# Longer loop bodies in the projection and split stages, and a reordered bias preparation that loads each bias row once

A Trainium2 kernel in raw Bass, reviewed for correctness before it was run.

## The reference

~~~python
import numpy as np
import jax
import jax.numpy as jnp
def _softmax(x, axis=-1):
    return jax.nn.softmax(x, axis=axis)
def _gelu(x):
    return jax.nn.gelu(x, approximate=True)
def _silu(x):
    return jax.nn.silu(x)
def _sigmoid(x):
    return jax.nn.sigmoid(x)
def _layernorm(x, axis=-1, eps=1e-5):
    m = jnp.mean(x, axis=axis, keepdims=True)
    v = jnp.var(x, axis=axis, keepdims=True)
    return (x - m) / jnp.sqrt(v + eps)
def _scatter_add(tgt, idx, src, axis=0):
    return tgt.at[idx].add(src)
def _segment_sum(src, seg, n):
    return jax.ops.segment_sum(src, seg, n)
kernel_name = 'mk_adj_resnorm_d1_adj_256_c81e37'
def setup_inputs(seed: int = 0):
    np.random.seed(seed)
    _w = jnp.asarray
    def _rec_inputs():
        import jax
        import jax.numpy as jnp
        _gk = jax.random.key(seed)
        x = -0.0005207 + 1.001 * jax.random.normal(jax.random.fold_in(_gk, 1), (8192, 256), jnp.float32)
        _a = jax.random.bernoulli(jax.random.fold_in(_gk, 2), 0.000976562, (8192, 8192))
        _a = jnp.logical_or(_a, jnp.swapaxes(_a, -1, -2))
        _a = jnp.logical_or(_a, jnp.eye(8192, dtype=bool))
        adj = _a.astype(jnp.int32)
        return x, adj
    x, adj = _rec_inputs()
    def _L0_gnn_setup():
        import jax, jax.numpy as jnp
        import numpy as np
        N = 8192
        F_IN = 256
        F_OUT = 256
        S = 128
        D_INNER = 512
        def _ln(x, g, b, eps=1e-05):
            m = x.mean(-1, keepdims=True)
            v = ((x - m) ** 2).mean(-1, keepdims=True)
            return (x - m) / jnp.sqrt(v + eps) * g + b
        key = jax.random.key(seed)
        ks = jax.random.split(key, 20)
        s = 0.05
        d = {}
        d['h'] = jax.random.normal(ks[0], (N, F_IN), dtype=jnp.float32)
        d['adj'] = jax.random.randint(ks[1], (N, N), 0, 2, dtype=jnp.int32)
        d['W'] = jax.random.normal(ks[2], (F_IN, F_OUT), dtype=jnp.float32) * s
        d['a_src'] = jax.random.normal(ks[3], (F_OUT, 1), dtype=jnp.float32) * s
        d['a_dst'] = jax.random.normal(ks[4], (F_OUT, 1), dtype=jnp.float32) * s
        d['W_bcdt'] = jax.random.normal(ks[5], (F_OUT, 3 * S), dtype=jnp.float32) * s
        d['b_bcdt'] = jnp.zeros((3 * S,), jnp.float32)
        d['abp_w'] = jax.random.normal(ks[6], (S, F_OUT), dtype=jnp.float32) * s
        d['abp_b'] = jnp.zeros((F_OUT,), jnp.float32)
        d['cp_w'] = jax.random.normal(ks[7], (S, 1), dtype=jnp.float32) * s
        d['cp_b'] = jnp.zeros((1,), jnp.float32)
        d['W_hz'] = jax.random.normal(ks[8], (F_OUT, 2 * D_INNER), dtype=jnp.float32) * s
        d['b_hz'] = jnp.zeros((2 * D_INNER,), jnp.float32)
        d['out_w'] = jax.random.normal(ks[9], (D_INNER, F_OUT), dtype=jnp.float32) * s
        d['out_b'] = jnp.zeros((F_OUT,), jnp.float32)
        d['fe1_w'] = jax.random.normal(ks[10], (F_OUT, D_INNER), dtype=jnp.float32) * s
        d['fe1_b'] = jnp.zeros((D_INNER,), jnp.float32)
        d['fe_ln_g'] = jnp.ones((D_INNER,), jnp.float32)
        d['fe_ln_b'] = jnp.zeros((D_INNER,), jnp.float32)
        d['fe2_w'] = jax.random.normal(ks[11], (D_INNER, F_OUT), dtype=jnp.float32) * s
        d['fe2_b'] = jnp.zeros((F_OUT,), jnp.float32)
        d['A'] = jax.random.uniform(ks[12], (S,), minval=1.0, maxval=64.0, dtype=jnp.float32)
        d['D'] = jnp.ones((1,), jnp.float32)
        d['g1_w'] = jax.random.normal(ks[13], (2 * F_OUT, 2 * F_OUT), dtype=jnp.float32) * s
        d['g1_b'] = jnp.zeros((2 * F_OUT,), jnp.float32)
        d['g_ln_g'] = jnp.ones((2 * F_OUT,), jnp.float32)
        d['g_ln_b'] = jnp.zeros((2 * F_OUT,), jnp.float32)
        d['g2_w'] = jax.random.normal(ks[14], (2 * F_OUT, F_OUT), dtype=jnp.float32) * s
        d['g2_b'] = jnp.zeros((F_OUT,), jnp.float32)
        d['ln_g'] = jnp.ones((F_OUT,), jnp.float32)
        d['ln_b'] = jnp.zeros((F_OUT,), jnp.float32)
        return d
    _L0_gnn_all = _L0_gnn_setup()
    _L0_gnn_in = {k: v for k, v in _L0_gnn_all.items() if k in ('W', 'a_src', 'a_dst', 'W_bcdt', 'b_bcdt', 'abp_w', 'abp_b', 'cp_w', 'cp_b', 'W_hz', 'b_hz', 'out_w', 'out_b', 'fe1_w', 'fe1_b', 'fe_ln_g', 'fe_ln_b', 'fe2_w', 'fe2_b', 'A', 'D', 'g1_w', 'g1_b', 'g_ln_g', 'g_ln_b', 'g2_w', 'g2_b', 'ln_g', 'ln_b', )}
    del _L0_gnn_all
    return {
        "x": x,
        "adj": adj,
        "L0_gnn_W": _L0_gnn_in["W"],
        "L0_gnn_a_src": _L0_gnn_in["a_src"],
        "L0_gnn_a_dst": _L0_gnn_in["a_dst"],
        "L0_gnn_W_bcdt": _L0_gnn_in["W_bcdt"],
        "L0_gnn_b_bcdt": _L0_gnn_in["b_bcdt"],
        "L0_gnn_abp_w": _L0_gnn_in["abp_w"],
        "L0_gnn_abp_b": _L0_gnn_in["abp_b"],
        "L0_gnn_cp_w": _L0_gnn_in["cp_w"],
        "L0_gnn_cp_b": _L0_gnn_in["cp_b"],
        "L0_gnn_W_hz": _L0_gnn_in["W_hz"],
        "L0_gnn_b_hz": _L0_gnn_in["b_hz"],
        "L0_gnn_out_w": _L0_gnn_in["out_w"],
        "L0_gnn_out_b": _L0_gnn_in["out_b"],
        "L0_gnn_fe1_w": _L0_gnn_in["fe1_w"],
        "L0_gnn_fe1_b": _L0_gnn_in["fe1_b"],
        "L0_gnn_fe_ln_g": _L0_gnn_in["fe_ln_g"],
        "L0_gnn_fe_ln_b": _L0_gnn_in["fe_ln_b"],
        "L0_gnn_fe2_w": _L0_gnn_in["fe2_w"],
        "L0_gnn_fe2_b": _L0_gnn_in["fe2_b"],
        "L0_gnn_A": _L0_gnn_in["A"],
        "L0_gnn_D": _L0_gnn_in["D"],
        "L0_gnn_g1_w": _L0_gnn_in["g1_w"],
        "L0_gnn_g1_b": _L0_gnn_in["g1_b"],
        "L0_gnn_g_ln_g": _L0_gnn_in["g_ln_g"],
        "L0_gnn_g_ln_b": _L0_gnn_in["g_ln_b"],
        "L0_gnn_g2_w": _L0_gnn_in["g2_w"],
        "L0_gnn_g2_b": _L0_gnn_in["g2_b"],
        "L0_gnn_ln_g": _L0_gnn_in["ln_g"],
        "L0_gnn_ln_b": _L0_gnn_in["ln_b"],
    }
def reference(x, adj, L0_gnn_W, L0_gnn_a_src, L0_gnn_a_dst, L0_gnn_W_bcdt, L0_gnn_b_bcdt, L0_gnn_abp_w, L0_gnn_abp_b, L0_gnn_cp_w, L0_gnn_cp_b, L0_gnn_W_hz, L0_gnn_b_hz, L0_gnn_out_w, L0_gnn_out_b, L0_gnn_fe1_w, L0_gnn_fe1_b, L0_gnn_fe_ln_g, L0_gnn_fe_ln_b, L0_gnn_fe2_w, L0_gnn_fe2_b, L0_gnn_A, L0_gnn_D, L0_gnn_g1_w, L0_gnn_g1_b, L0_gnn_g_ln_g, L0_gnn_g_ln_b, L0_gnn_g2_w, L0_gnn_g2_b, L0_gnn_ln_g, L0_gnn_ln_b):
    import jax
    import jax.numpy as jnp
    def _L0_gnn_ref(h, adj, W, a_src, a_dst, W_bcdt, b_bcdt, abp_w, abp_b, cp_w, cp_b, W_hz, b_hz, out_w, out_b, fe1_w, fe1_b, fe_ln_g, fe_ln_b, fe2_w, fe2_b, A, D, g1_w, g1_b, g_ln_g, g_ln_b, g2_w, g2_b, ln_g, ln_b):
        import jax, jax.numpy as jnp
        import numpy as np
        N = 8192
        F_IN = 256
        F_OUT = 256
        S = 128
        D_INNER = 512
        def _ln(x, g, b, eps=1e-05):
            m = x.mean(-1, keepdims=True)
            v = ((x - m) ** 2).mean(-1, keepdims=True)
            return (x - m) / jnp.sqrt(v + eps) * g + b
        Wh = h @ W
        e = Wh @ a_src + (Wh @ a_dst).T
        e = jnp.where(e > 0, e, 0.2 * e)
        e = jnp.where(adj > 0, e, jnp.float32(-9000000000000000.0))
        attn = jax.nn.softmax(e, axis=1)
        h_attn = attn @ Wh
        h_enh = jax.nn.silu(_ln(Wh @ fe1_w + fe1_b, fe_ln_g, fe_ln_b)) @ fe2_w + fe2_b
        BCdt = Wh @ W_bcdt + b_bcdt
        B, C, dt = jnp.split(BCdt, 3, axis=1)
        Asm = jax.nn.softmax(dt + A[None, :], axis=1)
        ab = Asm * B @ abp_w + abp_b
        hs = Wh * ab
        hz = hs @ W_hz + b_hz
        h_part, z = jnp.split(hz, 2, axis=1)
        hs = (h_part * jax.nn.silu(z) + h_part * D) @ out_w + out_b
        c_proj = C @ cp_w + cp_b
        hs = hs * (1.0 + c_proj)
        comb = jnp.concatenate([h_attn, hs], axis=1)
        g = jax.nn.sigmoid(jax.nn.silu(_ln(comb @ g1_w + g1_b, g_ln_g, g_ln_b)) @ g2_w + g2_b)
        fused = g * h_attn + (1.0 - g) * hs + h_enh
        return _ln(fused, ln_g, ln_b)
    x = _layernorm(x + _L0_gnn_ref(x, adj, L0_gnn_W, L0_gnn_a_src, L0_gnn_a_dst, L0_gnn_W_bcdt, L0_gnn_b_bcdt, L0_gnn_abp_w, L0_gnn_abp_b, L0_gnn_cp_w, L0_gnn_cp_b, L0_gnn_W_hz, L0_gnn_b_hz, L0_gnn_out_w, L0_gnn_out_b, L0_gnn_fe1_w, L0_gnn_fe1_b, L0_gnn_fe_ln_g, L0_gnn_fe_ln_b, L0_gnn_fe2_w, L0_gnn_fe2_b, L0_gnn_A, L0_gnn_D, L0_gnn_g1_w, L0_gnn_g1_b, L0_gnn_g_ln_g, L0_gnn_g_ln_b, L0_gnn_g2_w, L0_gnn_g2_b, L0_gnn_ln_g, L0_gnn_ln_b), axis=-1)
    return x
_drawn_inputs = setup_inputs
def setup_inputs(seed=0):
    import zlib
    import numpy as np
    out = dict(_drawn_inputs(seed))
    spreads = {'L0_gnn_b_bcdt': (0.0, 0.647),
     'L0_gnn_abp_b': (0.0, 0.46),
     'L0_gnn_b_hz': (0.0, 0.308),
     'L0_gnn_out_b': (0.0, 0.333),
     'L0_gnn_fe1_b': (0.0, 0.1),
     'L0_gnn_fe_ln_g': (1.0, 0.2),
     'L0_gnn_fe_ln_b': (0.0, 0.1),
     'L0_gnn_fe2_b': (0.0, 0.1),
     'L0_gnn_g1_b': (0.0, 0.418),
     'L0_gnn_g_ln_g': (1.0, 0.6),
     'L0_gnn_g_ln_b': (0.0, 2.0),
     'L0_gnn_g2_b': (0.0, 0.8),
     'L0_gnn_ln_g': (1.0, 0.2),
     'L0_gnn_ln_b': (0.0, 0.1)}
    factors = {'L0_gnn_a_src': 3.551, 'L0_gnn_abp_w': 8.0, 'L0_gnn_A': 8.0, 'L0_gnn_g1_w': 2.711}
    for name, (base, spread) in spreads.items():
        noise = np.random.default_rng([zlib.crc32(name.encode()), seed]).standard_normal(out[name].shape)
        drawn = base * np.exp(spread * noise) if base else spread * noise
        out[name] = jnp.asarray(drawn.astype(out[name].dtype))
    for name, factor in factors.items():
        out[name] = (out[name] * factor).astype(out[name].dtype)
    return out
~~~

## The kernel before

This version passed the check below.

Parts that the change does not touch are left out, as marked.

~~~python
from contextlib import ExitStack
import concourse.bass as bass
from concourse import mybir
F32 = mybir.dt.float32
F32R = mybir.dt.float32r
BF16 = mybir.dt.bfloat16
I32 = mybir.dt.int32
ALU = mybir.AluOpType
ACT = mybir.ActivationFunctionType
AX = mybir.AxisListType
RED = bass.bass_isa.ReduceOp
P = 128
SLOPE = 0.2
EPS = 1e-5
RANGE_MAX = 64.0
STRIPS = 4
ROWS = STRIPS * P
CHUNK = 4
def build(nc, x, adj, w, out):
    N, F = x.shape
    TILES = N // P
    GROUPS = N // ROWS
    FK = F // P
    FE = F + 2
    NCH = TILES // CHUNK
    with ExitStack() as ctx:
        dims = dict(N=N, F=F, TILES=TILES, GROUPS=GROUPS, FK=FK, FE=FE, NCH=NCH)
        wh_rows = nc.dram_tensor("wh_rows", [N, FE], F32, kind="Internal").ap()
        att_rows = nc.dram_tensor("att_rows", [N, FE], F32, kind="Internal").ap()
        r_row = nc.dram_tensor("r_row", [N], F32, kind="Internal").ap()
        dsh_row = nc.dram_tensor("dsh_row", [N], F32, kind="Internal").ap()
        def sb(name, shape, dt=F32):
            return ctx.enter_context(nc.sbuf_tensor(name, shape, dt))
        keep = dict(
            ident=sb("ident", [P, P]), identb=sb("identb", [P, P], BF16),
            s=sb("s_all", [P, TILES]), d=sb("d_all", [P, TILES]),
            q=sb("q_all", [P, TILES]), f=sb("f_all", [P, TILES]),
            ext=sb("ext", [P, 2]), flag=sb("flag", [P, 1], I32), whsum=sb("whsum", [P, F]),
        )
        with ExitStack() as parts:
            with nc.sbuf_tensor("wh_all", [P, TILES, FE], F32, side="right") as wh_all:
                project(nc, dims, x, w, keep, wh_all, wh_rows, r_row, dsh_row)
                g_hi, g_lo = (parts.enter_context(nc.sbuf_tensor(n, [P, TILES, FE], F32R)) for n in ("g_hi", "g_lo"))
                split_parts(nc, dims, keep, wh_all, g_hi, g_lo)
            attend(nc, dims, adj, keep, g_hi, g_lo, wh_rows, att_rows, r_row, dsh_row)
        fuse(nc, dims, x, w, keep, wh_rows, att_rows, out)
def clear(nc, sems):
    with nc.Block() as block:
        @block.sync
        def _(sp):
            for s in sems:
                sp.sem_clear(s)
def project(nc, dims, x, w, keep, wh, wh_rows, r_row, dsh_row):
    F, TILES, FK, FE = dims["F"], dims["TILES"], dims["FK"], dims["FE"]
    LOAD = 4
    BODY = 2 * LOAD
    SLOTS = 4
    STEPS = TILES // BODY
    ident, identb, s_all, d_all = keep["ident"], keep["identb"], keep["s"], keep["d"]
    q_all, f_all, ext, flag, whsum = keep["q"], keep["f"], keep["ext"], keep["flag"], keep["whsum"]
    with ExitStack() as ctx:
        def sb(name, shape, dt=F32):
            return ctx.enter_context(nc.sbuf_tensor(name, shape, dt))
        sems = []
        def sem(name):
            sems.append(ctx.enter_context(nc.semaphore(name)))
            return sems[-1]
        w_sb = sb("w_sb", [P, FK, F])
        a_bc = sb("a_bc", [P, 2, F])
        xin = sb("xin", [P, BODY, F])
        xt = sb("xt", [P, SLOTS, FK, P])
        junk = sb("junk", [P, SLOTS, 2, F])
        wsum = sb("wsum", [P, F])
        ones = sb("ones", [P, P])
        loc = sb("loc", [P, 3])
        bias = sb("bias", [P, 2])
        rarg = sb("rarg", [P, 2, TILES])
        rd = sb("rd", [P, 2, TILES])
        rdt = sb("rdt", [P, P])
        rng = sb("rng", [P, 1])
        ps_x = ctx.enter_context(nc.psum_tensor("ps_x", [P, SLOTS, 512], F32))
        ps_w = ctx.enter_context(nc.psum_tensor("ps_w", [P, SLOTS, 512], F32))
        ps_r, ps_s = ps_x[:, 0, :], ps_w[:, 0, :]
        weights_in = sem("pr_weights_in")
        x_in = [sem(f"pr_x_in{k}") for k in range(2)]
        cleared = sem("pr_cleared")
        ident_ready = sem("pr_ident_ready")
        x_turned = sem("pr_x_turned")
        xt_ready = sem("pr_xt_ready")
        wh_made = sem("pr_wh_made")
        wh_ready = sem("pr_wh_ready")
        sd_done = sem("pr_sd_done")
        sum_done = sem("pr_sum_done")
        wh_stored = sem("pr_wh_stored")
        stat = sem("pr_stat")
# ... lines 96 to 103 left out
        with nc.Block() as block:
            @block.sync
            def _(sp):
                sp.dma_start(w_sb[:, :, :], w["W"].rearrange("(k p) n -> p k n", p=P)).then_inc(weights_in, 16)
                sp.dma_start(a_bc[:, 0, :], w["a_src"].rearrange("f o -> (f o)").partition_broadcast(P)).then_inc(weights_in, 16)
                sp.dma_start(a_bc[:, 1, :], w["a_dst"].rearrange("f o -> (f o)").partition_broadcast(P)).then_inc(weights_in, 16)
                xv = x.rearrange("(b t p) f -> b p t f", t=LOAD, p=P)
                whv = wh_rows.rearrange("(b t p) f -> b p t f", t=LOAD, p=P)
                for h in range(2):
                    sp.dma_start(xin[:, h * LOAD:(h + 1) * LOAD, :], xv[h]).then_inc(x_in[h], 16)
                def store(b):
                    sp.wait_ge(wh_ready, b * LOAD + (LOAD + SLOTS))
                    sp.dma_start(whv[bass.ds(b, 1)].rearrange("b p t f -> (b p) t f"), wh[:, bass.ds(b * LOAD, LOAD), :]).then_inc(wh_stored, 16)
                with sp.Fori(1, STEPS) as i:
                    for h in range(2):
                        sp.wait_ge(x_turned, (i - 1) * BODY + (h + 1) * LOAD)
                        sp.dma_start(xin[:, h * LOAD:(h + 1) * LOAD, :], xv[bass.ds(i * 2 + h, 1)].rearrange("b p t f -> (b p) t f")).then_inc(x_in[h], 16)
                        store((i - 1) * 2 + h)
                for h in range(2):
                    store((STEPS - 1) * 2 + h)
                sp.wait_ge(wh_stored, 16 * (TILES // LOAD))
                sp.wait_ge(rdt_ready, 1)
                sp.dma_start(r_row.rearrange("(t p) -> t p", p=P), rdt[0:TILES, :]).then_inc(r_stored, 16)
                sp.dma_start(dsh_row.rearrange("(t p) -> t p", p=P), rdt[TILES:2 * TILES, :]).then_inc(r_stored, 16)
                sp.wait_ge(r_stored, 32)
            @block.gpsimd
            def _(pool):
                pool.sem_inc(sum_done, 1)
                nc.gpsimd.memset(ident[:, :], 0.0).then_inc(cleared, 1)
                nc.gpsimd.memset(identb[:, :], 0.0).then_inc(cleared, 1)
                nc.gpsimd.memset(wh[:, :, F:F + 1], 1.0).then_inc(cleared, 1)
                nc.gpsimd.memset(wh[:, :, F + 1:F + 2], 0.0).then_inc(cleared, 1)
                nc.gpsimd.memset(wsum[:, :], 0.0).then_inc(cleared, 1)
                nc.gpsimd.memset(ones[:, :], 1.0).then_inc(cleared, 1)
                pool.wait_ge(cleared, 6)
                for t in (ident, identb):
                    nc.gpsimd.affine_select(out=t[:, :], in_=t[:, :], compare_op=ALU.not_equal, fill=1.0,
                                            base=0, pattern=[[-1, P]], channel_multiplier=1).then_inc(ident_ready, 1)
                with pool.Fori(0, TILES) as t:
                    pool.wait_ge(wh_ready, t + 1 + SLOTS)
                    pool.wait_ge(sum_done, t + 1)
                    nc.gpsimd.tensor_tensor(wsum[:, :], wsum[:, :], wh[:, bass.ds(t, 1), 0:F].rearrange("p a f -> p (a f)"), ALU.add).then_inc(sum_done, 1)
                pool.wait_ge(stat, 3)
                nc.gpsimd.partition_all_reduce(ext[:, :], loc[:, 0:2], P, RED.max).then_inc(ext_ready, 1)
            @block.tensor
            def _(pe):
                pe.wait_ge(ident_ready, 2)
                pe.wait_ge(weights_in, 48)
                with pe.Fori(0, STEPS) as i:
                    def turn(k):
                        if k % LOAD == 0:
                            pe.wait_ge(x_in[k // LOAD], i * 16 + 16)
                        for c in range(FK):
                            last = nc.tensor.transpose(ps_x[:, k % SLOTS, c * P:(c + 1) * P], xin[:, k, c * P:(c + 1) * P], ident[:, :])
                        last.then_inc(x_turned, 1)
                    def product(k):
                        pe.wait_ge(xt_ready, i * BODY + k + 1)
                        pe.wait_ge(wh_ready, i * BODY + k + 1)
                        for c in range(FK):
                            last = nc.tensor.matmul(ps_w[:, k % SLOTS, 0:F], xt[:, k % SLOTS, c, :], w_sb[:, c, :],
                                                    start=(c == 0), stop=(c == FK - 1))
                        last.then_inc(wh_made, 1)
                    turn(0)
                    for k in range(1, BODY):
                        turn(k)
                        product(k - 1)
                    product(BODY - 1)
                pe.wait_ge(exp_done, 1)
                pe.wait_ge(rarg_ready, 2)
                nc.tensor.transpose(ps_r[:, 0:P], rd[:, :, :].rearrange("p a t -> p (a t)"), ident[:, :]).then_inc(rd_turned, 1)
                pe.wait_ge(sum_done, TILES + 1)
                nc.tensor.matmul(ps_s[:, 0:F], ones[:, :], wsum[:, :], start=True, stop=True).then_inc(sum_spread, 1)
            @block.scalar
            def _(act):
                act.sem_inc(wh_ready, SLOTS)
                with act.Fori(0, STEPS) as i:
                    def turned_copy(k):
                        act.wait_ge(x_turned, i * BODY + k + 1)
                        nc.scalar.copy(xt[:, k % SLOTS, :, :].rearrange("p c n -> p (c n)"), ps_x[:, k % SLOTS, 0:F]).then_inc(xt_ready, 1)
                    def wh_copy(k):
                        act.wait_ge(wh_made, i * BODY + k + 1)
                        nc.scalar.copy(wh[:, bass.ds(i * BODY + k, 1), 0:F].rearrange("p a f -> p (a f)"), ps_w[:, k % SLOTS, 0:F]).then_inc(wh_ready, 1)
                    turned_copy(0)
                    for k in range(1, BODY):
                        turned_copy(k)
                        wh_copy(k - 1)
                    wh_copy(BODY - 1)
                act.wait_ge(bias_ready, 2)
                act.wait_ge(rarg_ready, 1)
                nc.scalar.activation(rd[:, 0, :], rarg[:, 1, :], ACT.Exp).then_inc(exp_done, 1)
                nc.scalar.activation(q_all[:, :], d_all[:, :], ACT.Exp, bias=bias[:, 0:1], scale=1.0 - SLOPE).then_inc(exp_done, 1)
                nc.scalar.activation(f_all[:, :], d_all[:, :], ACT.Exp, bias=bias[:, 1:2], scale=SLOPE).then_inc(exp_done, 1)
            @block.vector
            def _(dve):
                dve.sem_inc(sd_done, SLOTS)
                dve.wait_ge(weights_in, 48)
                with dve.Fori(0, TILES // SLOTS) as i:
                    for k in range(SLOTS):
                        dve.wait_ge(wh_ready, i * SLOTS + k + 1 + SLOTS)
                        dve.wait_ge(sd_done, i * SLOTS + k + 1)
                        for a, dst in enumerate((s_all, d_all)):
                            last = nc.vector.scalar_tensor_tensor(
                                out=junk[:, k, a, :], in0=wh[:, bass.ds(i * SLOTS + k, 1), 0:F].rearrange("p a f -> p (a f)"), scalar=1.0, in1=a_bc[:, a, :],
                                op0=ALU.mult, op1=ALU.mult, accum_out=dst[:, bass.ds(i * SLOTS + k, 1)])
                        last.then_inc(sd_done, 1)
                dve.wait_ge(sd_done, TILES + SLOTS)
                nc.vector.tensor_reduce(loc[:, 0:1], d_all[:, :], AX.X, ALU.max).then_inc(stat, 1)
                nc.vector.tensor_reduce(loc[:, 2:3], d_all[:, :], AX.X, ALU.min).then_inc(stat, 1)
                dve.wait_ge(stat, 2)
                nc.vector.tensor_scalar(loc[:, 1:2], loc[:, 2:3], -1.0, None, ALU.mult).then_inc(stat, 1)
                dve.wait_ge(ext_ready, 1)
                nc.vector.tensor_scalar(bias[:, 0:1], ext[:, 0:1], SLOPE - 1.0, None, ALU.mult).then_inc(bias_ready, 1)
                nc.vector.tensor_scalar(bias[:, 1:2], ext[:, 0:1], -SLOPE, None, ALU.mult).then_inc(bias_ready, 1)
                nc.vector.tensor_tensor(rng[:, :], ext[:, 0:1], ext[:, 1:2], ALU.add).then_inc(bias_ready, 1)
                dve.wait_ge(bias_ready, 3)
                nc.vector.tensor_scalar(flag[:, :], rng[:, :], RANGE_MAX, None, ALU.is_le).then_inc(stat, 1)
                nc.vector.tensor_scalar(rarg[:, 0, :], s_all[:, :], SLOPE - 1.0, bias[:, 0:1], ALU.mult, ALU.add).then_inc(stat, 1)
                dve.wait_ge(stat, 5)
                nc.vector.tensor_scalar(rarg[:, 1, :], rarg[:, 0, :], 0.0, None, ALU.min).then_inc(rarg_ready, 1)
                nc.vector.tensor_scalar(rd[:, 1, :], d_all[:, :], ext[:, 1:2], None, ALU.add).then_inc(rarg_ready, 1)
                dve.wait_ge(rd_turned, 1)
                nc.vector.tensor_copy(rdt[:, :], ps_r[:, 0:P]).then_inc(rdt_ready, 1)
# ... lines 226 to 228 left out
def attend(nc, dims, adj, keep, g_hi, g_lo, wh_rows, att_rows, r_row, dsh_row):
    F, TILES, GROUPS, FE, NCH = (dims[k] for k in ("F", "TILES", "GROUPS", "FE", "NCH"))
    W = CHUNK * P
    LOADS = 4
    MASKS = 2
    QS = CHUNK
    SPLITS = CHUNK
    identb, ident = keep["identb"], keep["ident"]
    q_all, f_all, flag = keep["q"], keep["f"], keep["flag"]
    with ExitStack() as ctx:
        def sb(name, shape, dt=F32):
            return ctx.enter_context(nc.sbuf_tensor(name, shape, dt))
        sems = []
        def sem(name):
            sems.append(ctx.enter_context(nc.semaphore(name)))
# ... lines 244 to 251 left out
        acc = ctx.enter_context(nc.psum_tensor("acc", [P, STRIPS, 512], F32))
        turned = ctx.enter_context(nc.psum_tensor("turned", [P, CHUNK, 1024], BF16))
# ... lines 254 to 268 left out
        LAST_TILE = GROUPS * TILES
        slow = slow_path(nc, dims, adj, keep, wh_rows, att_rows, dsh_row, sem, sb,
                         dict(adj=adj_sb, mask=mask, r_bc=r_bc, qm=qm, stage=stage), acc, turned)
        with nc.Block() as block:
            @block.sync
            def _(sp):
# ... lines 275 to 278 left out
                def load_r(g, slot):
                    sp.dma_start(r_bc[:, slot, :], r_row[bass.ds(g * ROWS, ROWS)].partition_broadcast(P)).then_inc(r_in, 16)
                fast = sp.value_load(flag[0:1, 0:1], min_val=0, max_val=1)
                with sp.If(fast == 1):
# ... lines 283 to 289 left out
                    with sp.Fori(1, GROUPS) as g:
                        sp.wait_ge(q_made, (g - 1) * TILES + CHUNK)
                        sp.dma_start(r_bc[:, bass.ds(g % 2, 1), :],
                                     r_row[bass.ds(g * ROWS, ROWS)].partition_broadcast(P)).then_inc(r_in, 16)
                        with sp.Fori(0, NCH // LOADS) as b:
                            for k in range(LOADS):
# ... lines 296 to 299 left out
            @block.gpsimd
            def _(pool):
                fast = pool.value_load(flag[0:1, 0:1], min_val=0, max_val=1)
                with pool.If(fast == 1):
                    with pool.Fori(0, GROUPS * NCH // LOADS) as b:
                        for k in range(LOADS):
                            pool.wait_ge(adj_in[k], b * 16 + 16)
                            pool.wait_ge(turn_done, (b * LOADS + k + 1) * CHUNK)
                            pool.sem_inc(mask_begun, 1)
                            nc.gpsimd.tensor_scalar(mask[:, k % MASKS, :, :].rearrange("p s j -> p (s j)"),
                                                    adj_sb[:, k, :, :].rearrange("p s j -> p (s j)"),
                                                    0.0, None, ALU.is_gt).then_inc(mask_ready, 1)
                    nc.gpsimd.drain().then_inc(mask_ready, 1)
                with pool.Else():
                    slow["pool"](pool)
# ... lines 315 to 361 left out
            def _(dve):
                BODY = 2 * CHUNK
                def mul_mask(t, j, slot, k):
                    dve.wait_ge(turn_done, t + 1 + MASKS * CHUNK)
                    dve.wait_ge(lo_ready, t + 1)
                    nc.vector.scalar_tensor_tensor(
                        out=qm[:, k % QS, :], in0=r_bc[:, slot, :], scalar=q_all[:, bass.ds(j, 1)],
                        in1=turned[:, k % CHUNK, 0:ROWS], op0=ALU.max, op1=ALU.mult).then_inc(q_made, 1)
                def low_part(t, k):
                    dve.wait_ge(hi_ready, t + 1)
                    dve.wait_ge(split_free, t + 1)
                    nc.vector.tensor_tensor(q_lo[:, k % SPLITS, :], qm[:, k % QS, :], q_hi[:, k % SPLITS, :].bitcast(F32),
                                            ALU.subtract).then_inc(lo_ready, 1)
                fast = dve.value_load(flag[0:1, 0:1], min_val=0, max_val=1)
                with dve.If(fast == 1):
                    dve.sem_inc(q_made, CHUNK)
                    dve.sem_inc(lo_ready, QS)
                    with dve.Fori(0, GROUPS // 2) as gg:
                        for slot in range(2):
                            with dve.Fori(0, TILES // BODY) as b:
                                dve.wait_ge(r_in, gg * 32 + 16 * (slot + 1))
                                base = gg * (2 * TILES) + slot * TILES + b * BODY
                                for k in range(BODY):
                                    mul_mask(base + k, b * BODY + k, slot, k)
                                    if k >= 1:
                                        low_part(base + (k - 1), k - 1)
                                low_part(base + (BODY - 1), BODY - 1)
                with dve.Else():
                    slow["vector"](dve)
            @block.scalar
            def _(act):
                BODY = 2 * CHUNK
                def high_part(t, k):
                    act.wait_ge(q_made, t + 1 + CHUNK)
                    act.wait_ge(split_free, t + 1)
                    nc.scalar.copy(q_hi[:, k % SPLITS, :], qm[:, k % QS, :]).then_inc(hi_ready, 1)
                def evacuate(g):
                    for s in range(STRIPS):
                        if s == 0:
                            act.wait_ge(stage_stored, (g + 1) * (16 * STRIPS))
                            act.wait_ge(split_free, (g + 1) * TILES + SPLITS)
                        nc.scalar.copy(stage[:, s, :], acc[:, s, 0:FE]).then_inc(acc_free, 1)
                    for s in range(STRIPS):
                        act.wait_ge(acc_free, g * STRIPS + s + 1 + STRIPS)
                        act.dma_start(att_v[bass.ds(g, 1), s, :, :].rearrange("g p c -> (g p) c"), stage[:, s, :]).then_inc(stage_stored, 16)
                def body(base, g_out=None):
                    for k in range(BODY):
                        high_part(base + k, k)
                        if g_out is not None and k == 3:
                            evacuate(g_out)
                fast = act.value_load(flag[0:1, 0:1], min_val=0, max_val=1)
                with act.If(fast == 1):
                    act.sem_inc(acc_free, STRIPS)
                    act.sem_inc(stage_stored, 16 * STRIPS)
                    for k in range(BODY):
                        high_part(k, k)
                    with act.Fori(0, GROUPS - 1) as g:
                        with act.Fori(1, TILES // BODY) as b:
                            body(g * TILES + b * BODY)
                        body(g * TILES + TILES, g_out=g)
                    with act.Fori(1, TILES // BODY) as b:
                        body((GROUPS - 1) * TILES + b * BODY)
                    evacuate(GROUPS - 1)
                    act.wait_ge(stage_stored, 16 * STRIPS * (GROUPS + 1))
                with act.Else():
                    slow["scalar"](act)
        clear(nc, sems)
def split_parts(nc, dims, keep, wh_all, g_hi, g_lo):
    TILES = dims["TILES"]
    f_all = keep["f"]
    with nc.semaphore("sp_hi_made") as hi_made, nc.semaphore("sp_lo_made") as lo_made:
        def tile(t, at):
            return t[:, bass.ds(at, 1), :].rearrange("p a f -> p (a f)")
        with nc.Block() as block:
            @block.scalar
            def _(act):
                with act.Fori(0, TILES) as t:
                    nc.scalar.activation(tile(g_hi, t), tile(wh_all, t), ACT.Copy,
                                         scale=f_all[:, bass.ds(t, 1)]).then_inc(hi_made, 1)
            @block.vector
            def _(dve):
                with dve.Fori(0, TILES) as t:
                    dve.wait_ge(hi_made, t + 1)
                    nc.vector.scalar_tensor_tensor(
                        out=tile(g_lo, t), in0=tile(wh_all, t), scalar=f_all[:, bass.ds(t, 1)],
                        in1=tile(g_hi, t).bitcast(F32), op0=ALU.mult, op1=ALU.subtract).then_inc(lo_made, 1)
def slow_path(nc, dims, adj, keep, wh_rows, att_rows, dsh_row, sem, sb, buf, acc, turned):
    F, TILES, FE = dims["F"], dims["TILES"], dims["FE"]
    W = CHUNK * P
    C = dims["N"] // W
    ident, s_all, ext = keep["ident"], keep["s"], keep["ext"]
    nbr = buf["adj"][:, 0, 0, :]
    whc = buf["adj"][:, 1, :, :].rearrange("p s j -> p (s j)").bitcast(F32)[:, 0:CHUNK * FE].rearrange("p (k f) -> p k f", k=CHUNK)
    dsh, wt = buf["r_bc"][:, 0, :], buf["r_bc"][:, 1, :]
    picked, z, lz, ex = (buf["qm"][:, i, :] for i in range(4))
    total = buf["stage"][:, 0, :]
    ps_t = turned[:, 0, :].bitcast(F32)
    mx = sb("sl_mx", [P, C])
    row = sb("sl_row", [P, 6])
    in1, in2, stored = sem("sl_in1"), sem("sl_in2"), sem("sl_stored")
    pick1 = sem("sl_pick1")
    max_done = sem("sl_max_done")
    row_step = sem("sl_row_step")
    z_done, lz_done, ex_done, pick2 = sem("sl_z_done"), sem("sl_lz_done"), sem("sl_ex_done"), sem("sl_pick2")
    turn, wt_done, prod = sem("sl_turn"), sem("sl_wt_done"), sem("sl_prod")
    add_done = sem("sl_add_done")
    zeroed = sem("sl_zeroed")
    settled = sem("sl_settled")
    def sync(sp):
        def load(t, c, signal):
            sp.dma_start(nbr, adj[bass.ds(t * P, P), bass.ds(c * W, W)]).then_inc(signal, 16)
            sp.dma_start(dsh, dsh_row[bass.ds(c * W, W)].partition_broadcast(P)).then_inc(signal, 16)
        with sp.Fori(0, TILES) as t:
            with sp.Fori(0, C) as c:
# ... lines 476 to 480 left out
            with sp.Fori(0, C) as c:
# ... lines 482 to 485 left out
                load(t, c, in2)
                sp.dma_start(whc, wh_rows[bass.ds(c * W, W), :].rearrange("(k p) f -> p k f", p=P)).then_inc(in2, 16)
            sp.wait_ge(add_done, t * C + C + 1)
            sp.sem_inc(settled, 1)
            sp.dma_start(att_rows[bass.ds(t * P, P), :], total).then_inc(stored, 16)
        sp.wait_ge(stored, 16 * (TILES + 1))
    def pool(eng):
        eng.sem_inc(stored, 16)
        eng.sem_inc(max_done, 1)
# ... lines 495 to 509 left out
    def scalar(act):
        with act.Fori(0, TILES) as t:
            with act.Fori(0, C) as c:
                act.wait_ge(lz_done, t * C + c + 1)
                nc.scalar.activation(ex, lz, ACT.Exp, bias=row[:, 5:6]).then_inc(ex_done, 1)
    def vector(dve):
        def neighbours(src, signal, count):
            nc.vector.scalar_tensor_tensor(out=picked, in0=nbr, scalar=0.0, in1=src, op0=ALU.is_gt, op1=ALU.mult).then_inc(signal, 1)
            dve.wait_ge(signal, count)
        with dve.Fori(0, TILES) as t:
            with dve.Fori(0, C) as c:
                dve.wait_ge(in1, (t * C + c) * 32 + 32)
                neighbours(dsh, pick1, t * C + c + 1)
                nc.vector.tensor_reduce(mx[:, bass.ds(c, 1)], picked, AX.X, ALU.max).then_inc(max_done, 1)
            def step(i, ins):
                ins.then_inc(row_step, 1)
# ... lines 526 to 536 left out
            with dve.Fori(0, C) as c:
                n = t * C + c
                dve.wait_ge(in2, n * 48 + 48)
                nc.vector.tensor_scalar(z, dsh, row[:, 0:1], row[:, 3:4], ALU.add, ALU.min).then_inc(z_done, 1)
                dve.wait_ge(z_done, n + 1)
                nc.vector.scalar_tensor_tensor(out=lz, in0=z, scalar=SLOPE, in1=z, op0=ALU.mult, op1=ALU.max).then_inc(lz_done, 1)
                dve.wait_ge(ex_done, n + 1)
                neighbours(ex, pick2, n + 1)
# ... lines 545 to 548 left out
                dve.wait_ge(add_done, n + 1)
                nc.vector.tensor_tensor(total, total, acc[:, 0, 0:FE], ALU.add).then_inc(add_done, 1)
    return dict(sync=sync, pool=pool, tensor=tensor, scalar=scalar, vector=vector)
def fuse(nc, dims, x, w, keep, wh_rows, att_rows, out):
    F, TILES, GROUPS, FE, FK, N = (dims[k] for k in ("F", "TILES", "GROUPS", "FE", "FK", "N"))
    S = w["abp_w"].shape[0]
    DI = w["fe1_w"].shape[1]
# ... lines 556 to 566 left out
    LO_ROW = 32
    with ExitStack() as ctx:
        def sb(name, shape, dt=F32):
            return ctx.enter_context(nc.sbuf_tensor(name, shape, dt))
# ... lines 571 to 596 left out
        ps = ctx.enter_context(nc.psum_tensor("ps", [P, 8, 512], F32))
# ... lines 598 to 605 left out
        sems = {n: ctx.enter_context(nc.semaphore("fu_" + n)) for n in steps if n not in dma_steps}
        for n in dma_steps:
            for s in range(STRIPS):
                sems[n, s] = ctx.enter_context(nc.semaphore(f"fu_{n}{s}"))
# ... lines 610 to 644 left out
        with nc.Block() as block:
# ... lines 646 to 740 left out
            def _(act):
                def high(k, name, dst, width, scale=1.0):
                    k.need("t_" + name)
                    k.done("hi_" + name, nc.scalar.activation(dst[:, k.s, 0:width], bank("t_" + name, k)[:, 0:width], ACT.Copy, scale=scale))
# ... lines 745 to 822 left out
            @block.gpsimd
            def _(pool):
                def inverse_std(k, n):
                    k.need(n + "_mv")
# ... lines 827 to 870 left out
            def _(dve):
                def low(k, name, dst, hi_t, width, scale=1.0):
                    k.need("hi_" + name)
                    k.done("lo_" + name, nc.vector.scalar_tensor_tensor(
# ... lines 875 to 957 left out
                def g_gn(k):
                    gain(k, "g", v, "g_ln_g")
                    k.need("g_g")
                    k.done("g_n", nc.vector.tensor_tensor(v[:, k.s, :], v[:, k.s, :], vec["g_ln_b"][:, :], ALU.add))
                def g_v(k):
                    twice_silu(k, "g")
                def lo_g(k):
                    low(k, "g", vt_lo, vt_hi, G1, 0.5)
                def m(k):
                    k.need("tg", "dl")
                    k.done("m", nc.vector.scalar_tensor_tensor(out=tg[:, k.s, :], in0=tg[:, k.s, :], scalar=1.0, in1=ha[:, k.s, :],
                                                               op0=ALU.add, op1=ALU.mult))
                def f(k):
                    k.need("m", "hh")
                    k.free("stored")
                    k.done("f", nc.vector.scalar_tensor_tensor(out=fused[:, k.s, :], in0=tg[:, k.s, :], scalar=0.5, in1=he[:, k.s, :],
                                                               op0=ALU.mult, op1=ALU.add))
                def f_st(k):
                    moments(k, "f", "f", fused[:, k.s, :])
# ... lines 977 to 1004 left out
                    body(g, True)
                prev = [Strip(dve, GROUPS - 1, s) for s in range(STRIPS)]
                for step in (m, f, f_st, f_mv, f_g, o_st, o_mv):
                    for k in prev:
                        step(k)
def prepare(nc, w, mats, bias_of, bias_at, NB, LO_ROW, hi, lo, brow, ones, vec, cpw, cpb1, d2, half):
    with ExitStack() as ctx:
        def sb(name, shape, dt=F32):
            return ctx.enter_context(nc.sbuf_tensor(name, shape, dt))
        def sem(name):
            return ctx.enter_context(nc.semaphore(name))
        raw = {n: sb(n + "_raw", [P, k, c]) for n, (_, k, c) in mats.items()}
        braw = sb("braw", [LO_ROW + 1, NB])
        bhi = sb("bhi", [LO_ROW + 1, NB], F32R)
        small = sb("small", [P, 2])
        araw = sb("araw", [LO_ROW + 1, cpw.shape[1]])
        raw_in = {n: sem("wp_in_" + n) for n in mats}
        vec_in = sem("wp_vec_in")
        bias_in = sem("wp_bias_in")
        cleared = sem("wp_cleared")
        hi_made = sem("wp_hi_made")
        lo_made = sem("wp_lo_made")
        bias_hi = sem("wp_bias_hi")
        summed = sem("wp_summed")
        done = sem("wp_done")
        S = cpw.shape[1]
        DT = bias_at["W_bcdt"] + 2 * S
        n_vec = len(vec) + 3
        n_bias = 2 * len(mats) + 2
        with nc.Block() as block:
            @block.sync
            def _(sp):
                for n, (m, k, c) in mats.items():
                    sp.dma_start(raw[n][:, :, :], m.rearrange("(k p) c -> p k c", p=P)).then_inc(raw_in[n], 16)
            @block.scalar
            def _(act):
                for n in mats:
                    row = w[bias_of[n]].rearrange("(o c) -> o c", o=1)
                    at = slice(bias_at[n], bias_at[n] + mats[n][2])
                    for r in (0, LO_ROW):
                        act.dma_start(braw[r:r + 1, at], row).then_inc(bias_in, 16)
                for r in (0, LO_ROW):
                    act.dma_start(araw[r:r + 1, :], w["A"].rearrange("(o c) -> o c", o=1)).then_inc(bias_in, 16)
                for n, t in vec.items():
                    act.dma_start(t[:, :], w[n].partition_broadcast(P)).then_inc(vec_in, 16)
                act.dma_start(cpw[:, :], w["cp_w"].rearrange("s o -> (s o)").partition_broadcast(P)).then_inc(vec_in, 16)
                act.dma_start(small[:, 0:1], w["cp_b"].partition_broadcast(P)).then_inc(vec_in, 16)
                act.dma_start(small[:, 1:2], w["D"].partition_broadcast(P)).then_inc(vec_in, 16)
                for n in mats:
                    act.wait_ge(raw_in[n], 16)
                    nc.scalar.copy(hi[n][:, :, :], raw[n][:, :, :]).then_inc(hi_made, 1)
                act.wait_ge(summed, 2)
                act.wait_ge(cleared, 1)
                nc.scalar.copy(brow[0:1, :], braw[0:1, :]).then_inc(bias_hi, 1)
                nc.scalar.copy(bhi[LO_ROW:LO_ROW + 1, :], braw[LO_ROW:LO_ROW + 1, :]).then_inc(bias_hi, 1)
            @block.gpsimd
            def _(pool):
                nc.gpsimd.memset(brow[:, :].bitcast(F32), 0.0).then_inc(cleared, 1)
                nc.gpsimd.memset(half[:, :], -0.5).then_inc(cleared, 1)
            @block.vector
            def _(dve):
                nc.vector.memset(ones[:, :].bitcast(F32), 1.0).then_inc(done, 1)
                for i, n in enumerate(mats):
                    dve.wait_ge(hi_made, i + 1)
                    nc.vector.tensor_tensor(lo[n][:, :, :], raw[n][:, :, :], hi[n][:, :, :].bitcast(F32),
                                            ALU.subtract).then_inc(lo_made, 1)
                dve.wait_ge(bias_in, 16 * n_bias)
                for r in (0, LO_ROW):
                    nc.vector.tensor_tensor(braw[r:r + 1, DT:DT + S], braw[r:r + 1, DT:DT + S], araw[r:r + 1, :], ALU.add).then_inc(summed, 1)
                dve.wait_ge(vec_in, 16 * n_vec)
                nc.vector.tensor_scalar(cpb1[:, :], small[:, 0:1], 1.0, None, ALU.add).then_inc(done, 1)
                nc.vector.tensor_scalar(d2[:, :], small[:, 1:2], 2.0, None, ALU.mult).then_inc(done, 1)
                dve.wait_ge(bias_hi, 2)
                nc.vector.tensor_tensor(brow[LO_ROW:LO_ROW + 1, :], braw[LO_ROW:LO_ROW + 1, :], bhi[LO_ROW:LO_ROW + 1, :].bitcast(F32),
                                        ALU.subtract).then_inc(done, 1)
_W = ["W", "a_src", "a_dst", "W_bcdt", "b_bcdt", "abp_w", "abp_b", "cp_w", "cp_b", "W_hz", "b_hz", "out_w", "out_b",
      "fe1_w", "fe1_b", "fe_ln_g", "fe_ln_b", "fe2_w", "fe2_b", "A", "D", "g1_w", "g1_b", "g_ln_g", "g_ln_b", "g2_w",
      "g2_b", "ln_g", "ln_b"]
def kernel(**inputs):
    import numpy as _np
    import concourse.bacc as _bacc
    from concourse import mybir as _mybir
    from concourse.bass_utils import run_bass_kernel_spmd as _run
    nc = _bacc.Bacc("TRN2", target_bir_lowering=False, num_devices=1)
    arrays, aps = {}, {}
    for name in ["x", "adj"] + ["L0_gnn_" + n for n in _W]:
        a = _np.ascontiguousarray(inputs[name])
        arrays[f"in_{name}"] = a
        aps[name] = nc.dram_tensor(f"in_{name}", a.shape, _mybir.dt.from_np(a.dtype), kind="ExternalInput").ap()
    out = nc.dram_tensor("out_0", aps["x"].shape, _mybir.dt.float32, kind="ExternalOutput").ap()
    build(nc, aps["x"], aps["adj"], {n: aps["L0_gnn_" + n] for n in _W}, out)
    r = _run(nc, [arrays], core_ids=[0])
    return r.results[0]["out_0"]
~~~

## The change

The change cuts loop and DMA overhead in the stages around the attention. `project` moves `x` and `wh` in blocks of eight tiles with sixteen tiles per trip, and the running sum and `split_parts` loops are unrolled by four and by eight. `prepare` loads each bias and `A` into one row only, adds `A` early on the vector engine, and copies the finished row to partition `LO_ROW` with one on-chip DMA. The high and low bias parts are then made between the weight splits instead of after them.

~~~diff
--- before.py
+++ after.py
@@ -51,9 +51,9 @@
             for s in sems:
                 sp.sem_clear(s)
 def project(nc, dims, x, w, keep, wh, wh_rows, r_row, dsh_row):
     F, TILES, FK, FE = dims["F"], dims["TILES"], dims["FK"], dims["FE"]
-    LOAD = 4
+    LOAD = 8
     BODY = 2 * LOAD
     SLOTS = 4
     STEPS = TILES // BODY
     ident, identb, s_all, d_all = keep["ident"], keep["identb"], keep["s"], keep["d"]
@@ -138,12 +138,13 @@
                 pool.wait_ge(cleared, 6)
                 for t in (ident, identb):
                     nc.gpsimd.affine_select(out=t[:, :], in_=t[:, :], compare_op=ALU.not_equal, fill=1.0,
                                             base=0, pattern=[[-1, P]], channel_multiplier=1).then_inc(ident_ready, 1)
-                with pool.Fori(0, TILES) as t:
-                    pool.wait_ge(wh_ready, t + 1 + SLOTS)
-                    pool.wait_ge(sum_done, t + 1)
-                    nc.gpsimd.tensor_tensor(wsum[:, :], wsum[:, :], wh[:, bass.ds(t, 1), 0:F].rearrange("p a f -> p (a f)"), ALU.add).then_inc(sum_done, 1)
+                with pool.Fori(0, TILES // SLOTS) as i:
+                    for t in (i * SLOTS + k for k in range(SLOTS)):
+                        pool.wait_ge(wh_ready, t + 1 + SLOTS)
+                        pool.wait_ge(sum_done, t + 1)
+                        nc.gpsimd.tensor_tensor(wsum[:, :], wsum[:, :], wh[:, bass.ds(t, 1), 0:F].rearrange("p a f -> p (a f)"), ALU.add).then_inc(sum_done, 1)
                 pool.wait_ge(stat, 3)
                 nc.gpsimd.partition_all_reduce(ext[:, :], loc[:, 0:2], P, RED.max).then_inc(ext_ready, 1)
             @block.tensor
             def _(pe):
@@ -431,21 +432,23 @@
     f_all = keep["f"]
     with nc.semaphore("sp_hi_made") as hi_made, nc.semaphore("sp_lo_made") as lo_made:
         def tile(t, at):
             return t[:, bass.ds(at, 1), :].rearrange("p a f -> p (a f)")
+        BODY = 8
         with nc.Block() as block:
             @block.scalar
             def _(act):
-                with act.Fori(0, TILES) as t:
-                    nc.scalar.activation(tile(g_hi, t), tile(wh_all, t), ACT.Copy,
-                                         scale=f_all[:, bass.ds(t, 1)]).then_inc(hi_made, 1)
+                with act.Fori(0, TILES // BODY) as b:
+                    for t in (b * BODY + k for k in range(BODY)):
+                        nc.scalar.activation(tile(g_hi, t), tile(wh_all, t), ACT.Copy, scale=f_all[:, bass.ds(t, 1)]).then_inc(hi_made, 1)
             @block.vector
             def _(dve):
-                with dve.Fori(0, TILES) as t:
-                    dve.wait_ge(hi_made, t + 1)
-                    nc.vector.scalar_tensor_tensor(
-                        out=tile(g_lo, t), in0=tile(wh_all, t), scalar=f_all[:, bass.ds(t, 1)],
-                        in1=tile(g_hi, t).bitcast(F32), op0=ALU.mult, op1=ALU.subtract).then_inc(lo_made, 1)
+                with dve.Fori(0, TILES // BODY) as b:
+                    for t in (b * BODY + k for k in range(BODY)):
+                        dve.wait_ge(hi_made, t + 1)
+                        nc.vector.scalar_tensor_tensor(
+                            out=tile(g_lo, t), in0=tile(wh_all, t), scalar=f_all[:, bass.ds(t, 1)],
+                            in1=tile(g_hi, t).bitcast(F32), op0=ALU.mult, op1=ALU.subtract).then_inc(lo_made, 1)
 def slow_path(nc, dims, adj, keep, wh_rows, att_rows, dsh_row, sem, sb, buf, acc, turned):
     F, TILES, FE = dims["F"], dims["TILES"], dims["FE"]
     W = CHUNK * P
     C = dims["N"] // W
@@ -1025,13 +1028,14 @@
         hi_made = sem("wp_hi_made")
         lo_made = sem("wp_lo_made")
         bias_hi = sem("wp_bias_hi")
         summed = sem("wp_summed")
+        bias_again = sem("wp_bias_again")
         done = sem("wp_done")
         S = cpw.shape[1]
         DT = bias_at["W_bcdt"] + 2 * S
         n_vec = len(vec) + 3
-        n_bias = 2 * len(mats) + 2
+        n_bias = len(mats) + 1
         with nc.Block() as block:
             @block.sync
             def _(sp):
                 for n, (m, k, c) in mats.items():
@@ -1040,44 +1044,45 @@
             def _(act):
                 for n in mats:
                     row = w[bias_of[n]].rearrange("(o c) -> o c", o=1)
                     at = slice(bias_at[n], bias_at[n] + mats[n][2])
-                    for r in (0, LO_ROW):
-                        act.dma_start(braw[r:r + 1, at], row).then_inc(bias_in, 16)
-                for r in (0, LO_ROW):
-                    act.dma_start(araw[r:r + 1, :], w["A"].rearrange("(o c) -> o c", o=1)).then_inc(bias_in, 16)
+                    act.dma_start(braw[0:1, at], row).then_inc(bias_in, 16)
+                act.dma_start(araw[0:1, :], w["A"].rearrange("(o c) -> o c", o=1)).then_inc(bias_in, 16)
                 for n, t in vec.items():
                     act.dma_start(t[:, :], w[n].partition_broadcast(P)).then_inc(vec_in, 16)
                 act.dma_start(cpw[:, :], w["cp_w"].rearrange("s o -> (s o)").partition_broadcast(P)).then_inc(vec_in, 16)
                 act.dma_start(small[:, 0:1], w["cp_b"].partition_broadcast(P)).then_inc(vec_in, 16)
                 act.dma_start(small[:, 1:2], w["D"].partition_broadcast(P)).then_inc(vec_in, 16)
-                for n in mats:
+                act.wait_ge(summed, 1)
+                act.dma_start(braw[LO_ROW:LO_ROW + 1, :], braw[0:1, :]).then_inc(bias_again, 16)
+                for i, n in enumerate(mats):
                     act.wait_ge(raw_in[n], 16)
                     nc.scalar.copy(hi[n][:, :, :], raw[n][:, :, :]).then_inc(hi_made, 1)
-                act.wait_ge(summed, 2)
-                act.wait_ge(cleared, 1)
-                nc.scalar.copy(brow[0:1, :], braw[0:1, :]).then_inc(bias_hi, 1)
-                nc.scalar.copy(bhi[LO_ROW:LO_ROW + 1, :], braw[LO_ROW:LO_ROW + 1, :]).then_inc(bias_hi, 1)
+                    if i == 1:
+                        act.wait_ge(cleared, 1)
+                        nc.scalar.copy(brow[0:1, :], braw[0:1, :]).then_inc(bias_hi, 1)
+                        act.wait_ge(bias_again, 16)
+                        nc.scalar.copy(bhi[LO_ROW:LO_ROW + 1, :], braw[LO_ROW:LO_ROW + 1, :]).then_inc(bias_hi, 1)
             @block.gpsimd
             def _(pool):
                 nc.gpsimd.memset(brow[:, :].bitcast(F32), 0.0).then_inc(cleared, 1)
                 nc.gpsimd.memset(half[:, :], -0.5).then_inc(cleared, 1)
             @block.vector
             def _(dve):
                 nc.vector.memset(ones[:, :].bitcast(F32), 1.0).then_inc(done, 1)
+                dve.wait_ge(bias_in, 16 * n_bias)
+                nc.vector.tensor_tensor(braw[0:1, DT:DT + S], braw[0:1, DT:DT + S], araw[0:1, :], ALU.add).then_inc(summed, 1)
                 for i, n in enumerate(mats):
                     dve.wait_ge(hi_made, i + 1)
                     nc.vector.tensor_tensor(lo[n][:, :, :], raw[n][:, :, :], hi[n][:, :, :].bitcast(F32),
                                             ALU.subtract).then_inc(lo_made, 1)
-                dve.wait_ge(bias_in, 16 * n_bias)
-                for r in (0, LO_ROW):
-                    nc.vector.tensor_tensor(braw[r:r + 1, DT:DT + S], braw[r:r + 1, DT:DT + S], araw[r:r + 1, :], ALU.add).then_inc(summed, 1)
+                    if i == 3:
+                        dve.wait_ge(bias_hi, 2)
+                        nc.vector.tensor_tensor(brow[LO_ROW:LO_ROW + 1, :], braw[LO_ROW:LO_ROW + 1, :],
+                                                bhi[LO_ROW:LO_ROW + 1, :].bitcast(F32), ALU.subtract).then_inc(done, 1)
                 dve.wait_ge(vec_in, 16 * n_vec)
                 nc.vector.tensor_scalar(cpb1[:, :], small[:, 0:1], 1.0, None, ALU.add).then_inc(done, 1)
                 nc.vector.tensor_scalar(d2[:, :], small[:, 1:2], 2.0, None, ALU.mult).then_inc(done, 1)
-                dve.wait_ge(bias_hi, 2)
-                nc.vector.tensor_tensor(brow[LO_ROW:LO_ROW + 1, :], braw[LO_ROW:LO_ROW + 1, :], bhi[LO_ROW:LO_ROW + 1, :].bitcast(F32),
-                                        ALU.subtract).then_inc(done, 1)
 _W = ["W", "a_src", "a_dst", "W_bcdt", "b_bcdt", "abp_w", "abp_b", "cp_w", "cp_b", "W_hz", "b_hz", "out_w", "out_b",
       "fe1_w", "fe1_b", "fe_ln_g", "fe_ln_b", "fe2_w", "fe2_b", "A", "D", "g1_w", "g1_b", "g_ln_g", "g_ln_b", "g2_w",
       "g2_b", "ln_g", "ln_b"]
 def kernel(**inputs):
~~~

## The check

The check is the build for the chip, then a run in the instruction-level simulator with its race detector on. The run must end, and the outputs must be finite and agree with the reference within bounds. The ways it can end:

A. it passes
B. a data race: two accesses to the same memory (SBUF, PSUM or DRAM) that nothing orders, a PSUM bank conflict among them
C. a semaphore race: a wait that different increments can meet, or an increment or clear that is not ordered with a wait and can change what the wait sees
D. deadlock or hang: instructions wait on each other for ever, whether the build finds the cycle, the simulator stops, or the run times out
E. NaN or inf turns up in an output or on the way
F. wrong values: finite, but they differ from the reference by more than the check allows
G. a read of memory that was never written or still holds another tile's data, or an access out of bounds
H. the build refuses the kernel: no space, an operand or instruction that the hardware rules do not allow, or a check of the builder such as low-precision accumulation
I. the chip stops the program with an error

## The review, before the run

**Projection loads.** `LOAD = 8` gives `BODY = 16` and `STEPS = 4`. `xv` has 8 blocks: blocks 0 and 1 come before the loop, and `bass.ds(i * 2 + h, 1)` for i = 1..3 covers 2..7. A half of `xin` is refilled only after `sp.wait_ge(x_turned, (i - 1) * BODY + (h + 1) * LOAD)`, so its eight tiles have been transposed. Each `x_in[h]` has one DMA in flight, and PE waits 16, 32, 48, 64. Safe.

**Projection stores.** `store(b)` runs for b = 0..5 in the loop and 6, 7 after it. Its wait is `b * LOAD + (LOAD + SLOTS)`, at most 68. `wh_ready` starts at 4 and gains 64, so it reaches 68. The final wait is 16 × 8 = 128, matching eight stores. The memset columns F and F+1 are ordered before any store through `cleared`, `ident_ready`, PE and ACT.

**Deadlock in SP.** At i = 1, h = 1 it waits `x_turned` ≥ 16, then `wh_ready` ≥ 20. Both are reached inside PE trip 0, whose two halves were loaded before the loop. Before trip 1 needs `x_in[0]` ≥ 32, SP has waited only for `x_turned` ≥ 8. No cycle.

**PSUM and `xt` slots.** 16 is a multiple of `SLOTS`, so slot order carries over trips. `turn(k)` follows `product(k-2)`, which waited for the copy of tile k-2, so bank (k-4)%4 is free. `product(k)` waits `wh_ready` ≥ k+1; with the initial 4, that means tile k-4 has been copied out. `turned_copy(k)` follows `wh_copy(k-2)`, so the old `xt` slot has been read.

**Unrolled loops.** The `wsum` loop covers 16 × 4 = 64 tiles, still waiting `sum_done` ≥ t+1 before each in-place add; the end value is 65, as PE's `TILES + 1` requires. `split_parts` covers 8 × 8 tiles, and `hi_made` ≥ t+1 still guards each `g_hi` read. The generators read the live loop variable, so each `t` is the right expression.

**Space.** `xin` grows from 8 to 16 KiB per partition. The project buffers take about 36 KiB beside 66 KB of `wh_all`. The 198 KB of `wh_all`, `g_hi` and `g_lo` together comes after those buffers are freed and does not change.

**`prepare`, bias row.** One DMA per matrix plus one for `A` makes `len(mats) + 1`, equal to `n_bias`. DVE waits for the full total, adds `A` in place and raises `summed`. ACT waits `summed` ≥ 1 before issuing the copy to row 32, so the copy sees every bias and the sum. The Trainium skill's DMA page says only the full 16 means the data landed, and ACT waits `bias_again` ≥ 16 before reading row 32 into `bhi`. The concurrent read of row 0 into `brow[0:1]` is read against read. `araw` row 32 is no longer written, but it is no longer read either.

**`prepare`, low row.** `brow` is cleared by GpSimd; ACT waits `cleared` ≥ 1 before its copies, and DVE waits `bias_hi` ≥ 2. That chain orders the memset, the row-32 DMA and `bhi` before the subtraction. Its two inputs both start at partition 32, so they share a quadrant.

**`prepare`, cycle.** ACT issues all bias DMAs before waiting `summed`. DVE needs only those DMAs to raise it. DVE's `bias_hi` wait at i = 3 needs ACT steps placed after `hi` copy 1, which need only the DMA and GpSimd. Nothing in that chain waits on DVE's later work. The eight bias pairs in the inputs indicate eight matrices, so the `i == 3` branch is reached.

**Numerics.** The same adds happen in the same order. Row 32 is now a bit copy of row 0 instead of a separately computed equal value, so the high/low split is unchanged.

**Least trust.** The row-0-to-row-32 copy and its new semaphore `wp_bias_again` deserve the least trust. A stale start value there could let its wait pass early, and `split_parts` does not clear its own semaphores. That practice is old, and the earlier version's semaphores passed with it. Register pressure from sixteen offsets per trip is a smaller doubt: the values are short-lived.

Chances: A 90%, B 3%, C 2%, D 1%, E 0.5%, F 1%, G 0.5%, H 1.5%, I 0.5%.

Forecast: A

## The result

The version passed the check.

## Which parts matter

Each of these was run through the same check:

- the change without its part at lines 1033 to 1047 (from `n_bias = 2 * len(mats) + 2`) of the kernel before: passed the check
- the change without its part at lines 1053 to 1067 (from `for n in mats:`) of the kernel before: deadlocked ("DeadlockException: Deadlock detected! / simulate(): machine quiescent with 12 timeline(s) still parked — deadlock: /   core 0 I-2969: parked on SemWait { wait: SyncWait { sync_type: semaphore, id: 169, ant_name: Some("wp_summed"), wait_mode: sem_ge_imm, wait_value: Some(2), wait_reg: None }, receive_overhead_ns: 4 }")

## Why

**The early sum and the wait before the first split.** ACT now runs `act.wait_ge(summed, 1)` ahead of its `hi` loop. DVE raises `summed` ahead of its `lo` loop, after only the `ones` memset and `dve.wait_ge(bias_in, 16 * n_bias)`. ACT issues every DMA counted in `bias_in` before its own wait, so the chain moves forward.

Suppose DVE's add had stayed after its `lo` loop, as in the kernel before. DVE would wait for `hi_made` ≥ 1 while ACT, whose first `hi` copy stands behind its wait, waited for `summed`. Neither could move. That order was not run.

The run without the part at lines 1053 to 1067 decides the related question of counts. It brings back ACT's old tail: the `hi` loop, then `act.wait_ge(summed, 2)`. DVE's two old adds stand at later lines and remain removed. Counted from the diff header, line 1067 is the header of DVE's `lo` loop, so the early add just before it appears to go too. Whether it does or not, the kernel holds at most one increment of `summed`. In code order, ACT's wait stands after all its `hi` copies and before its two bias copies, and no later instruction can supply what is missing. The message shows ACT's wait with `wait_value: Some(2)`. DVE's `dve.wait_ge(bias_hi, 2)` at `i == 3` needs the two copies behind that wait, so by the code DVE stops there. This is a count that can never be met, not a pair of crossed waits.

**The number of loads.** The run without the part at lines 1033 to 1047 loads both rows again and waits for `2 * len(mats) + 2` DMAs. It passed. DVE still waits for all of them before raising `summed`, so the copy into row `LO_ROW` overwrites rows that have already landed. Loading one row therefore only saves work. What matters is that `n_bias` changes together with the loads: the old count with the new loads would leave DVE waiting for ever, and the new count with the old loads could be met by the wrong DMAs. Neither mix was run.

**The copied row.** `act.dma_start(braw[LO_ROW:LO_ROW + 1, :], braw[0:1, :])` is issued after `summed`, and the copy into `bhi` waits for `bias_again` ≥ 16. Row 0 is not written again, so the ACT read into `brow` beside the DMA is two reads. Without the `bias_again` wait, `bhi` could read a row still being filled. Not run.

**The low row.** ACT makes the two `bias_hi` copies in its `i == 1` trip, before its fourth `hi` copy. DVE's `i == 3` trip first waits for `hi_made` ≥ 4, so those copies have already been issued when it reaches `bias_hi`. `cleared` ≥ 1 puts the `brow` memset before both.

**Projection and split.** Four trips of sixteen tiles cover 64 tiles. The eight stores wait for `wh_ready` values from 12 to 68, and `wh_ready` ends at 4 + 64 = 68. `sum_done` still ends at 65. Sixteen is a multiple of `SLOTS`, so the slot order holds across trips. No run left these parts out.

**Not settled.** `mats` is built in lines not printed. Eight weight and bias pairs in the inputs, besides `cp_w` and `cp_b`, indicate that `i == 3` is reached, but if it were not, `brow`'s low row would stay zero, and whether the bounds would catch that is not shown. Nor is it printed what makes `wp_bias_again` start at zero; the pass supports that it does in the simulator.

## On a chip

No run on a chip is shown. The Trainium skill's DMA page says that only the full increment of 16 means all data has landed, and the `bias_again` wait asks for exactly that, provided the semaphore starts at zero; nothing shown establishes its start value on a chip.

## The review in hindsight

The forecast was right. The deciding step was "ACT issues all bias DMAs before waiting `summed`. DVE needs only those DMAs to raise it." It rests on DVE's add standing ahead of the `lo` loop, which the review used without saying so. Stating it would have shown how close the old order of DVE's code comes to a deadlock.

The review put least trust in the row copy and `wp_bias_again`. The runs bear more on `summed`: with ACT's old wait of 2 put back and at most one increment left, the kernel deadlocked, and the message shows that wait parked. The review did match the waits on `bias_in`, `summed`, `bias_again`, `cleared` and `bias_hi` with their increments, and the runs show no fault that it missed there.

One argument was weak. The doubt about a stale start value was closed with "That practice is old, and the earlier version's semaphores passed with it", which is not a line of code.

## What to carry to other kernels

When a change halves the number of loads or adds, find every wait on their semaphore and change the counts in the same step; a wait left at the old total is not met unless other increments make up the difference. When one engine's wait moves ahead of its loop, check that the other engine's increment also stands ahead of any wait on that loop's results. Where nothing else, such as a drain or a barrier, orders them, a DMA that copies one row to another needs a wait before it for the finished source, and a wait for its full increment (16 here) before the copy is read.
